# A change to a kernel

A Trainium2 kernel in raw Bass. Each change is traced through the code before it is run; then its result is given, and at the end why.

## The inputs

From the reference program:

~~~python
kernel_name = 'mk_gnn_preln_d2_gnn_r8_b52c8a'
~~~

The reference program's inputs, by name, type and shape:

~~~text
x: float32 [6250, 128]
src: int32 [106250]
dst: int32 [106250]
edge_attr_128: float32 [106250, 128]
edge_weight: float32 [106250]
L0_gnn_W_msg: float32 [384, 128]
L0_gnn_W_self: float32 [128, 128]
L1_gnn_W1_l: float32 [128, 128]
L1_gnn_b1_l: float32 [128]
L1_gnn_W1_r: float32 [128, 128]
L1_gnn_W2_l: float32 [128, 128]
L1_gnn_b2_l: float32 [128]
L1_gnn_W2_r: float32 [128, 128]
~~~

## The kernel

This version passes the check below. Parts that the changes do not touch are left out, as marked.

~~~python
from contextlib import ExitStack
import numpy as np
import concourse.bass as bass
from concourse import mybir
from concourse.alu_op_type import AluOpType as ALU
F32 = mybir.dt.float32
I32 = mybir.dt.int32
F32R = mybir.dt.float32r
BF16 = mybir.dt.bfloat16
U8 = mybir.dt.uint8
ACT = mybir.ActivationFunctionType
AX = mybir.AxisListType
N = 6250
E = 106250
D = 128
NB = 49
NP = NB * 128
NT = 831
EP = NT * 128
NV = 277
PADN = 6252
FAR = 30000
NWC = 13
NCAND = 18
# ... lines 25 to 31 stand in the diff
NDG = 2
# ... lines 33 to 39 stand in the diff
NMW = 32 * (NB - BM)
START0 = 15
G0 = 1
GE = 4
SUB = 8
# ... lines 45 to 51 stand in the diff
MEND = 30
UC = 0.37
UF = 0.3
PACE = 12
# ... lines 56 to 69 left out
NJ = 3
NR = 2
# ... lines 72 to 90 left out
def cand_start(w):
    return int(min(max((68 * w - 1030) // 128, 0), NT - NCAND))
# ... lines 93 to 96 left out
NIDX = 2 * NT + NV + NG
NCHK = KC + NWC * NCAND
def constants():
# ... lines 100 to 113 left out
    for k in range(NWC):
# ... lines 115 to 119 left out
        c[:, CC2 + k] = np.where(t0 == NT - NCAND, NCAND, NCAND - 1)
    return c
def layout(x, src, dst, ea, ew, wm, ws, w1l, b1, w1r, w2l, b2, w2r):
# ... lines 123 to 128 left out
    def fold(a):
        return np.ascontiguousarray(a.reshape(NV, 128, 3).transpose(1, 0, 2).reshape(128, NT))
    p = np.arange(128)
    chk = np.zeros((128, NCHK), np.int32)
    chk[:, KA:KA + 832] = dstf[(NT * p)[:, None] + np.arange(832)[None]]
    chk[:, KB:KB + 831] = dstf[(NT * p)[:, None] + 128 + np.arange(831)[None]]
# ... lines 135 to 144 left out
    idx = np.zeros((128, NIDX), np.int32)
    idx[:, 0:NT] = fold(srcp)
    idx[:, NT:2 * NT] = fold(dstp)
    idx[:, 2 * NT:2 * NT + NV] = b3[None]
    b3p = np.concatenate([b3, b3[-1:].repeat(4 * NG - NV)])
    idx[:, 2 * NT + NV:2 * NT + NV + NG] = b3p.reshape(NG, 4).T[p // 32]
    return {
        "x": np.concatenate([x, np.zeros((NP - N, D), np.float32)]),
        "ea": np.concatenate([ea, np.zeros((pad, D), np.float32)]),
# ... lines 154 to 157 left out
        "dsr": dstp.reshape(NT, 128),
        "rec": np.ascontiguousarray(np.stack([srcf, dstf], 1).reshape(-1, 1)),
        "eww": np.concatenate([ewp, np.zeros(256, np.float32)]).reshape(-1, 1),
        "wts": np.concatenate([ws, wm[0:D], wm[D:2 * D], wm[2 * D:], w1l.T, w1r.T, w2l.T, w2r.T], 1),
        "bia": np.ascontiguousarray(np.broadcast_to(np.concatenate([b1, b2])[None], (128, 2 * D))),
    }
def build(nc, A, out):
    ctx = ExitStack()
    def sb(name, shape, dt, where=ctx):
        return where.enter_context(nc.sbuf_tensor(name, shape, dt))
# ... lines 168 to 171 left out
    h_d = dram("h_d", (NP, D), F32)
    x1_d = dram("x1_d", (NP, D), F32)
# ... lines 174 to 178 left out
    g1_d = dram("g1_d", (NP, D), F32)
    g2_d = dram("g2_d", (NP, D), F32)
    r1_d = dram("r1_d", (NP, D), F32)
    r2_d = dram("r2_d", (NP, D), F32)
    with ctx:
        ps = [ctx.enter_context(nc.psum_tensor(f"ps{i}", [128, 512], F32)) for i in range(4)]
        pc = ctx.enter_context(nc.psum_tensor("pc", [128, 4, 512], F32))
        con = sb("con", [128, NCON], F32)
        idx = sb("idx", [128, NT], I32)
        ew = sb("ew", [128, NT], F32)
        W = sb("W", [128, 8, D], F32)
        bia = sb("bia", [128, 2, D], F32)
        flag = sb("flag", [1, 4], I32)
# ... lines 192 to 194 left out
        ve = sb("ve", [128, 2, 7], F32)
        sd = sb("sd", [128, 2, 7], F32)
        rs = sb("rs", [128, 2, 7], F32)
        nm = sb("nm", [128, 2, 7], F32)
# ... lines 199 to 204 stand in the diff
        wv = sb("wv", [128, 64], F32)
        vt = sb("vt", [128, 1], F32)
        pos = sb("pos", [128, 2, NWC], I32)
        invc = sb("invc", [128, NB], F32)
        drel = sb("drel", [128, NT], F32)
        OH = sb("OH", [128, 2, NCOV, 128], F32)
        ht = sb("ht", [128, 3, 128], F32)
        hT = sb("hT", [128, 2, 128], F32)
        rt = sb("rt", [128, 2, 128], F32)
        rowid = sb("rowid", [128, NG], F32)
        def scope(*shapes):
            with ExitStack() as part:
                return [sb(n, shape, dt, part) for n, shape, dt in shapes]
        hi, = scope(("hi", [128, NB, D], F32R))
        H = sb("H", [128, NB, D], F32)
        rows, rcm, win, wdl, wky = scope(
            ("rows", [128, NWC, 128], I32), ("rcm", [128, NWC, 128], F32), ("win", [128, NWC, 256], I32),
            ("wdl", [128, NWC, 128], F32), ("wky", [128, NWC, 128], F32))
        lo, Ut, sp7 = scope(("lo", [128, NB, D], F32R), ("Ut", [128, NU, 4, QG, 128], U8), ("sp7", [128, 2, 7, D], F32))
        Cb = sb("Cb", [128, 2, NB, 128], U8)
        Jt = sb("Jt", [128, NJ, 8, 196], BF16)
# ... lines 226 to 232 stand in the diff
            ("chk", [128, NCHK], I32), ("ck1", [128, 832], F32), ("ck2", [128, 832], I32), ("ck3", [128, 832], I32),
            ("cnd", [128, NWC, NCAND], F32))
        mxs, sms, lns, Kt, Dg, Sg, Pg, gT, aT, ut, xe, x2, rl, vs = scope(
            ("mxs", [128, NB], F32), ("sms", [128, NB], F32), ("lns", [128, NB], F32), ("Kt", [128, NK, 4, 512], F32R), ("Dg", [128, NDG, 12, D], F32), ("Sg", [128, NDG, 12, 32], F32),
            ("Pg", [128, NPR, D], F32), ("gT", [128, 2, D], F32), ("aT", [128, 2, 512], F32),
            ("ut", [128, 2, D], F32), ("xe", [128, 2, D], F32), ("x2", [128, 4, 4, D], F32), ("rl", [128, 4, 4, D], F32),
            ("vs", [128, NVS, VB, D], F32))
        slo = ExitStack()
        sdt = sb("sdt", [128, 2], I32, slo)
        swt = sb("swt", [128, 1], F32, slo)
        sdf = sb("sdf", [128, 1], F32, slo)
        sR = sb("sR", [128, 258], F32, slo)
        sdg = sb("sdg", [128, 128], F32, slo)
        sel = sb("sel", [128, 128], F32, slo)
        stp = sb("stp", [128, 128], F32, slo)
        sfm = sb("sfm", [128, 4], F32, slo)
        sid = sb("sid", [128, 1], I32, slo)
# ... lines 250 to 258 left out
        wp = sb("wp", [128, 3, NMW, 2], BF16)
        Dt = sb("Dt", [128, ND, 12, 257], F32)
        Sw = sb("Sw", [128, ND, 12, 32], F32)
        Pt = sb("Pt", [128, NPR, 257], F32)
        AB = sb("AB", [128, 2, 257], F32)
        Tb = sb("Tb", [128, 2, 384], F32)
        xt = sb("xt", [128, 3, 128], F32)
        x1 = sb("x1", [128, 3, 128], F32)
        tt = sb("tt", [128, 2, 128], F32)
        keyT = sb("keyT", [128, NB * 32, 2], BF16)
# ... lines 269 to 276 stand in the diff
        s_lw = sem("s_lw")
        s_xc = [sem(f"s_xc{i}") for i in range(7)]
        s_c1 = sem("s_c1")
# ... lines 280 to 294 left out
        def link(e, ins):
            chain[0] += 1
            ins.then_inc(s_dc, 1)
            e.wait_ge(s_dc, chain[0])
# ... lines 299 to 303 left out
        def common_sp(e):
# ... lines 305 to 308 left out
            e.dma_start(idx[:, :], A["idx"][:, 0:NT]).then_inc(s_li, 16)
            e.dma_start(dix[:, :], A["idx"][:, NT:NIDX]).then_inc(s_li, 16)
            e.dma_start(ew[:, :], A["ew"]).then_inc(s_li, 16)
            e.dma_start(W[:, :, :], A["wts"].rearrange("p (k f) -> p k f", f=D)).then_inc(s_lw, 16)
            e.dma_start(bia[:, :, :], A["bia"].rearrange("p (k f) -> p k f", f=D)).then_inc(s_lw, 16)
# ... lines 314 to 316 left out
        def common_dve(e):
# ... lines 318 to 322 left out
            link(e, e.tensor_tensor(cnd[:, :, :], cand, thr.unsqueeze(2).broadcast_to([128, NWC, NCAND]), ALU.is_lt))
            link(e, e.tensor_reduce(cnt[:, :], cnd[:, :, :], AX.X, ALU.add))
            link(e, e.scalar_tensor_tensor(c1f[:, :], cnt[:, :], -1.0, con[:, CT0:CT0 + NWC], ALU.add, ALU.add))
            link(e, e.tensor_scalar(c1f[:, :], c1f[:, :], 0.0, None, ALU.max))
# ... lines 327 to 329 left out
            e.scalar_tensor_tensor(wv[:, 26:29], chk[:, KL:KL + 3], -31.0, chk[:, KF:KF + 3], ALU.add, ALU.is_gt)
            e.tensor_tensor(wv[:, 29:30], chk[:, KG:KG + 1], con[:, CLB:CLB + 1], ALU.is_lt)
            e.tensor_tensor(wv[:, 30:31], chk[:, KH:KH + 1], con[:, CUB:CUB + 1], ALU.is_gt)
            link(e, e.tensor_tensor(ck1[:, 0:831], chk[:, KA:KA + 831], chk[:, KA + 1:KA + 832], ALU.is_gt))
            e.tensor_reduce(wv[:, 31:32], ck1[:, 0:831], AX.X, ALU.add)
            e.tensor_scalar(ck2[:, 0:831], chk[:, KA:KA + 831], 2, None, ALU.arith_shift_right)
            link(e, e.tensor_scalar(ck3[:, 0:831], chk[:, KB:KB + 831], 2, None, ALU.arith_shift_right))
            link(e, e.tensor_tensor(ck1[:, 0:831], ck2[:, 0:831], ck3[:, 0:831], ALU.is_equal))
            link(e, e.tensor_reduce(wv[:, 32:33], ck1[:, 0:831], AX.X, ALU.add))
            e.tensor_reduce(vt[:, :], wv[:, 0:33], AX.X, ALU.add).then_inc(s_v, 1)
            def stats(c):
# ... lines 341 to 344 left out
                link(e, last)
                for b in range(7):
                    last = e.bn_aggr(mv[:, i, b, :], st[:, i, b, :])
                link(e, last)
                e.tensor_scalar(ve[:, i, :], mv[:, i, :, 1], EPS, None, ALU.add).then_inc(s_ve, 1)
            def scale(c):
                i = c % 2
                e.wait_ge(s_sq, c + 1)
                link(e, e.reciprocal(rs[:, i, :], sd[:, i, :]))
                link(e, e.tensor_tensor(tm[:, i, :], rs[:, i, :], rs[:, i, :], ALU.mult))
                link(e, e.tensor_tensor(tm[:, i, :], tm[:, i, :], ve[:, i, :], ALU.mult))
                link(e, e.tensor_scalar(tm[:, i, :], tm[:, i, :], -0.5, 1.5, ALU.mult, ALU.add))
                if c >= 2:
                    e.wait_ge(s_ln, c - 1)
                link(e, e.tensor_tensor(rs[:, i, :], rs[:, i, :], tm[:, i, :], ALU.mult))
# ... lines 360 to 362 left out
            for c in range(7):
# ... lines 364 to 369 left out
                if c == 3:
                    e.wait_ge(s_rf, 16 * NWC)
                    link(e, e.tensor_tensor(rcm[:, :, :], rows[:, :, :],
                                            thr.unsqueeze(2).broadcast_to([128, NWC, 128]), ALU.is_lt))
                    link(e, e.tensor_reduce(cnt[:, :], rcm[:, :, :], AX.X, ALU.add))
# ... lines 375 to 414 left out
        def turns():
# ... lines 416 to 458 left out
            def mm(o, n, lhs, rhs, start, stop):
                return ("pe", lambda e, b: e.matmul(ps[3][:, o:o + n], lhs, rhs, start=start, stop=stop,
                                                    skip_group_check=True))
# ... lines 462 to 525 left out
        def general(me):
            def run(e):
                if me in ("sp", "pool"):
                    e.wait_ge(s_hst, 16 * 7)
                if me == "pool":
                    e.wait_ge(s_wf, 16 * (NWC + NKW))
                if me == "pe":
                    e.wait_ge(s_lw, 32)
                if me == "dve":
                    e.wait_ge(s_wf, 16 * (NWC + NKW))
# ... lines 536 to 538 left out
                def body(g, n, steps, i):
                    for s, (who, f) in enumerate(steps):
                        if who == me:
# ... lines 542 to 545 left out
                            if who == "pool":
                                ins.then_inc(s_pd[g], 16)
                                own = sum(w == "pool" for w, _ in steps)
                                nth = sum(w == "pool" for w, _ in steps[:s + 1])
                                e.wait_ge(s_pd[g], i * (16 * own) + 16 * nth)
# ... lines 551 to 573 left out
        def task(name, **parts):
            for who, part in parts.items():
                for i, f in enumerate(part if isinstance(part, list) else [part]):
# ... lines 577 to 584 left out
        NGP = final[BM - 1] + 1
        GQ0 = first[BM]
# ... lines 587 to 596 left out
        s_one, s_sw, s_p1, s_pe, s_oh, s_p2, s_ab, s_tr, s_tb, s_li0, s_rd, s_x1, s_q2, s_r2 = [
            sem(n) for n in ("s_one", "s_sw", "s_p1", "s_pe", "s_oh", "s_p2", "s_ab", "s_tr", "s_tb", "s_li0", "s_rd",
                             "s_x1", "s_q2", "s_r2")]
        s_iv, s_tab, s_tt, s_te, s_cn, s_cr, s_jr, s_cm, s_ce, s_sq1, s_q1, s_qe, s_mm = [
            sem(n) for n in ("s_iv", "s_tab", "s_tt", "s_te", "s_cn", "s_cr", "s_jr", "s_cm", "s_ce", "s_sq1", "s_q1",
                             "s_qe", "s_mm")]
        s_t1, s_t2, s_t3, s_t4, s_t5, s_t6, s_t7 = [sem(f"s_t{i}") for i in range(1, 8)]
        s_h, s_pt, s_pv, s_pr, s_pq = [sem(n) for n in ("s_h", "s_pt", "s_pv", "s_pr", "s_pq")]
        reader = {}
        def hand(bank, reads, value):
            before = reader.get(bank)
            reader[bank] = (reads, value)
            def wait(e):
                if before:
                    e.wait_ge(*before)
            return wait
        def group_tiles(g):
            return min(12, NT - 12 * g)
        def stored(e, ring, turns_):
            n = len(ring)
            for k in range(n):
                mine = [m for m in turns_ if m % n == k]
                if mine:
                    e.wait_ge(ring[k], 16 * (max(mine) // n + 1))
        def slots(e):
            e.wait_ge(s_li, 48)
            base = dix[:, NT:NT + NV]
            e.tensor_tensor(drel[:, :].rearrange("p (v j) -> p v j", j=3),
                            dix[:, 0:NT].rearrange("p (v j) -> p v j", j=3),
# ... lines 626 to 632 stand in the diff
        def windows(e):
            T = [128, NWC, 128]
            e.wait_ge(s_wf, 16 * (NWC + NKW))
            w = win[:, :, :].rearrange("p k (s two) -> p k s two", two=2)
            link(e, e.tensor_tensor(wdl[:, :, :], w[:, :, :, 1], thr.unsqueeze(2).broadcast_to(T), ALU.subtract))
            for j in range(4):
                link(e, e.tensor_scalar(wky[:, :, :], wdl[:, :, :], float(j), None, ALU.is_equal))
                link(e, e.tensor_reduce(cnq[:, :, j], wky[:, :, :], AX.X, ALU.add))
            e.sem_inc(s_cn, 1)
            link(e, e.tensor_scalar(wky[:, :, :], wdl[:, :, :], 3.0, 512.0, ALU.is_gt, ALU.mult))
            link(e, e.tensor_tensor(wdl[:, :, :], wdl[:, :, :], wky[:, :, :], ALU.add))
            link(e, e.tensor_scalar(rows[:, :, :], w[:, :, :, 0], 7, 2, ALU.arith_shift_right,
                                    ALU.logical_shift_left))
            link(e, e.tensor_tensor(wdl[:, :, :], wdl[:, :, :], rows[:, :, :], ALU.add))
            link(e, e.tensor_scalar(rows[:, :, :], w[:, :, :, 0], 127, None, ALU.bitwise_and))
            link(e, e.tensor_copy(wky[:, :, :], rows[:, :, :]))
# ... lines 649 to 654 left out
        def flip_tables(i):
            src, dst = ((wdl, keyT), (wky, remT))[i % 2]
            k0 = 4 * (i // 2)
            n = min(4, NWC - k0)
            bank = hand(2, s_te, i + 1)
            def pe(e):
                if i == 0:
                    e.wait_ge(s_tab, 1)
                bank(e)
# ... lines 664 to 672 left out
        def flip_weights():
            bank = hand(2, s_te, 9)
            def pe(e):
                bank(e)
                for k in range(NKW):
                    last = e.transpose(ps[2][:, 128 * k:128 * k + 128], wwin[:, k, :], ident)
                last.then_inc(s_tt, 1)
            def dve(e):
                o = 32 * BM - 128 * KW
                T = [128, NMW, 2]
                e.wait_ge(s_tt, 9)
                link(e, e.tensor_copy(wp[:, 0, :, :], ps[2][:, o:o + NMW].unsqueeze(2).broadcast_to(T)))
                link(e, e.tensor_tensor(wre[:, :], ps[2][:, o:o + NMW], wp[:, 0, :, 0], ALU.subtract))
                e.sem_inc(s_te, 1)
                link(e, e.tensor_copy(wp[:, 1, :, :], wre[:, :].unsqueeze(2).broadcast_to(T)))
                link(e, e.tensor_tensor(wre[:, :], wre[:, :], wp[:, 1, :, 0], ALU.subtract))
                link(e, e.tensor_copy(wp[:, 2, :, :], wre[:, :].unsqueeze(2).broadcast_to(T)))
            task("flip_weights", pe=pe, dve=dve)
        def flip_counts():
            bank = hand(2, s_iv, 1)
            def pe(e):
                e.wait_ge(s_cr, 32)
                bank(e)
                e.transpose(ps[2][:, 0:NB], cn49[:, :], ident[0:NB, 0:NB]).then_inc(s_tt, 1)
            def dve(e):
                e.wait_ge(s_tt, 10)
                link(e, e.tensor_scalar(invc[:, :], ps[2][:, 0:NB], 1.0, None, ALU.max))
                e.sem_inc(s_iv, 1)
                link(e, e.reciprocal(invc[:, :], invc[:, :]))
# ... lines 702 to 707 left out
        def slot_weights(e, S, s, g):
            n = group_tiles(g)
            T = [128, n, 32]
            link(e, e.tensor_tensor(S[:, s, 0:n, :], con[:, CI32:CI32 + 32].unsqueeze(1).broadcast_to(T),
                                    drel[:, 12 * g:12 * g + n].unsqueeze(2).broadcast_to(T), ALU.is_equal))
            return e.tensor_tensor(S[:, s, 0:n, :], S[:, s, 0:n, :],
                                   ew[:, 12 * g:12 * g + n].unsqueeze(2).broadcast_to(T), ALU.mult)
# ... lines 715 to 735 left out
        def level1(g):
            s = g % ND
            nw = group_tiles(g) // 3
            bank = hand(0, s_pe, g + 1)
# ... lines 740 to 752 left out
            def act(e):
# ... lines 754 to 758 left out
                e.activation(Pt[0:32 * nw, g % NPR, :], ps[0][0:32 * nw, 0:257], ACT.Copy).then_inc(s_pe, 1)
# ... lines 760 to 771 left out
        def level1_q(x):
# ... lines 773 to 775 left out
            bank = hand(0, s_qe, x + 1)
            def pe(e):
                e.wait_ge(s_eq[s], 64 * (x // 2) + 16 * nw)
                e.wait_ge(s_sq1, x + 1)
                bank(e)
                for j in range(3):
                    for i in range(nw):
                        t = 3 * i + j
                        last = e.matmul(ps[0][32 * i:32 * i + 32, 0:129], Sq[:, s, t, :], Dq[:, s, t, :],
                                        start=(j == 0), stop=(j == 2), skip_group_check=True)
                last.then_inc(s_q1, 1)
            def act(e):
                e.wait_ge(s_q1, x + 1)
                gone = [b for b in range(BM, NB) if first[b] <= g - NPQ]
# ... lines 790 to 795 left out
        def block_sum(b):
# ... lines 797 to 799 left out
            bank = hand(1, s_ab, n + 1)
            width, off = (257, 0) if b < BM else (129, 128)
            def rows_in(g):
                return 32 * (group_tiles(g) // 3)
            def dve(e):
                if n >= 2:
                    e.wait_ge(s_p2, n - 1)
                for i, g in enumerate(gs):
                    r = rows_in(g)
                    last = e.tensor_scalar(OH[0:r, n % 2, i, :], iota[0:r, :], 128.0 * b, rowid[0:r, g:g + 1],
                                           ALU.add, ALU.is_equal)
                last.then_inc(s_oh, 1)
            def pe(e):
                e.wait_ge(s_oh, n + 1)
                if b < BM:
# ... lines 815 to 817 left out
                bank(e)
                for i, g in enumerate(gs):
                    r = rows_in(g)
                    rhs = Pt[0:r, g % NPR, :] if b < BM else Pq[0:r, (g - GQ0) % NPQ, :]
# ... lines 822 to 824 left out
            def act(e):
                e.wait_ge(s_p2, n + 1)
                if n >= 2:
                    e.wait_ge(s_tr, n - 1)
                    e.wait_ge(s_rd, n - 1)
                e.activation(AB[:, n % 2, off:257], ps[1][:, 0:width], ACT.Copy).then_inc(s_ab, 1)
            def sp(e):
                if n >= 3:
                    e.wait_ge(s_rd, n - 2)
                e.dma_start(xt[:, n % 3, :], A["x"][128 * b:128 * b + 128, :]).then_inc(s_xt[n % 3], 16)
            task("block_sum", dve=dve, pe=pe, act=act, sp=sp)
        flipped = set()
        def block_flip(b):
            flipped.add(b)
            n = seq[b]
            bank = hand(1, s_tb, n + 1)
            if b >= BM:
                hand(2, s_tb, n + 1)
            def pe(e):
# ... lines 844 to 846 left out
                bank(e)
                for o, t in enumerate((AB[:, n % 2, 0:128], AB[:, n % 2, 128:256], H[:, b, :])):
                    if o or b < BM:
                        last = e.transpose(ps[1][:, 128 * o:128 * o + 128], t, ident)
                last.then_inc(s_tr, 1)
            def act(e):
                if n >= 2:
                    e.wait_ge(s_li0, n - 1)
                if b >= BM:
                    e.wait_ge(s_mm, 7 * (b - BM + 1))
# ... lines 857 to 860 left out
                    e.wait_ge(s_tr, n + 1)
                    e.activation(Tb[:, n % 2, :], ps[1][:, 0:384], ACT.Copy).then_inc(s_tb, 1)
            task("block_flip", pe=pe, act=act)
# ... lines 864 to 892 stand in the diff
            def variance(e):
                e.wait_ge(s_t2, n + 1)
                e.bn_aggr(mv[:, i, 0, :], st[:, i, 0, :]).then_inc(s_t3, 1)
            def shifted(e):
# ... lines 897 to 899 left out
                e.tensor_scalar(ve[:, i, 0:1], mv[:, i, 0, 1:2], EPS, None, ALU.add).then_inc(s_x1, 1)
            def sp(e):
                e.wait_ge(s_x1, n + 1)
                e.dma_start(x1_d[128 * b:128 * b + 128, :], x1[:, n % 3, :]).then_inc(s_xs[n % 3], 16)
# ... lines 904 to 908 left out
            task("block_mix", pe=pe, dve=[product, add, moments, variance, shifted], sp=[sp], act=[act])
        def block_norm(b):
# ... lines 911 to 921 left out
            def newton2(e):
                e.wait_ge(s_t5, n + 1)
                e.tensor_scalar(tm[:, i, 0:1], tm[:, i, 0:1], -0.5, 1.5, ALU.mult, ALU.add).then_inc(s_t6, 1)
# ... lines 925 to 931 left out
            def act(e):
                e.wait_ge(s_r2, n + 1)
                slot_free(e, n)
                e.activation(ht[:, n % 3, :], x1[:, n % 3, :], ACT.Relu, bias=nm[:, i, 0:1], scale=rs[:, i, 0:1])\
# ... lines 936 to 942 left out
        def give(L, b):
            m = len(turn_of)
            turn_of[L, b] = m
            bank = hand(1, s_pv, m + 1)
            def pe(e):
                e.wait_ge(s_h, m + 1)
                bank(e)
                e.transpose(ps[1][:, 384:512], ht[:, m % 3, :], ident).then_inc(s_pt, 1)
            def act(e):
# ... lines 952 to 954 left out
                if m >= 2:
                    e.wait_ge(s_pr, m - 1)
                e.activation(hT[:, m % 2, :], ps[1][:, 384:512], ACT.Copy).then_inc(s_pv, 1)
# ... lines 958 to 974 stand in the diff
            task("give_r", pe=pe, dve=dve, sp=sp)
        plain_blocks = list(range(BG))
# ... lines 977 to 986 stand in the diff
        def every(t, n):
            t = t.rearrange("p (c two) -> p c two", two=2)
            return t.unsqueeze(1).broadcast_to([128, n, t.shape[1], 2])
# ... lines 990 to 997 stand in the diff
                R = Rt[:, i // 2 % NR, :, :]
# ... lines 999 to 1025 stand in the diff
                    e.wait_ge(s_ce, t - 1)
                for j in range(4):
                    w = 4 * v + j
                    dst = pc[:, 2 * (t % 2) + j // 2, 256 * (j % 2):256 * (j % 2) + 196]
                    J = Jt[:, i % NJ, w, :]
                    own = Rt[:, i // 2 % NR, w + 8 * (i % 2), :]
                    if mine:
                        e.matmul(dst, own, J, start=True, stop=False)
                        e.matmul(dst, RW[:, m % 2, 0, w, :], J, start=False, stop=False)
                        last = e.matmul(dst, RW[:, m % 2, 1, w, :], J, start=False, stop=True)
                    else:
                        last = e.matmul(dst, own, J, start=True, stop=True)
                last.then_inc(s_cm, 1)
            def act(e):
                if i % 4 == 0 and not mine and n >= 2:
                    e.wait_ge(s_cs[n % 2], 16 * (n // 2))
                e.wait_ge(s_cm, t + 1)
                if mine and b > BM:
                    e.wait_ge(s_mm, 7 * (b - BM))
                o = 32 * (k % 4) + 16 * v
                dst = Mt[:, :, o:o + 16] if mine else Cb[:, n % 2, :, o:o + 16]
                src = pc[:, 2 * (t % 2):2 * (t % 2) + 2, :].rearrange("p x (w c) -> p (x w) c", c=256)[:, :, 0:196]
                e.activation(dst.rearrange("p q (w d) -> p w q d", d=4),
                             src.rearrange("p w (q d) -> p w q d", d=4), ACT.Copy).then_inc(s_ce, 1)
            def sp(e):
                e.wait_ge(s_ce, t + 1)
                e.dma_start(c_d[b], Cb[:, n % 2, :, :]).then_inc(s_cs[n % 2], 16)
            if i % 4 == 3 and v == 1 and not mine:
# ... lines 1054 to 1056 left out
        def all_counts(e):
            for k in range(2):
                e.wait_ge(s_cs[k], 16 * len(range(k, BG, 2)))
        def weigh(b, j):
            bank = hand(2, s_iv, 1) if j == 0 else None
# ... lines 1062 to 1068 stand in the diff
                    last = e.matmul(ps[2][:, 0:128], H[:, q, :], Mt[:, q, :], start=(q == 0), stop=(q == NB - 1))
                last.then_inc(s_mm, 1)
            task("weigh", pe=pe)
        stages = (block_sum, block_flip, block_mix, block_norm, lambda b: give(0, b), lambda b: give_r(0, b))
        s_u = [sem(f"s_u{i}") for i in range(NU)]
        s_s7 = [sem(f"s_s7{i}") for i in range(2)]
        s_gg = [sem(f"s_gg{i}") for i in range(NDG)]
        s_rl = [sem(f"s_rl{i}") for i in range(4)]
        s_xl = [sem(f"s_xl{i}") for i in range(4)]
        s_out = [sem(f"s_out{i}") for i in range(2)]
        s_ka, s_kv, s_dm, s_hl, s_hv, s_ge, s_ll, s_y, s_mx, s_ex, s_lg, s_v2, s_o = [
            sem(n) for n in ("s_ka", "s_kv", "s_dm", "s_hl", "s_hv", "s_ge", "s_ll", "s_y", "s_mx", "s_ex", "s_lg",
                             "s_v2", "s_o")]
# ... lines 1082 to 1088 stand in the diff
        odd = BG % 4
        chunks = [list(range(b, b + 4)) for b in range(odd, BG, 4)]
        if odd:
            chunks.insert(1, list(range(odd)))
# ... lines 1093 to 1095 left out
        groups = list(range(first[BG], NG)) if BG < NB else []
# ... lines 1097 to 1116 left out
        def cast(t):
# ... lines 1118 to 1120 left out
            def go(e):
                if t < NK:
                    e.wait_ge(s_p1, NGP)
                e.wait_ge(s_u[i % NU], 16 * (i // NU + 1))
                if t >= NK:
                    e.wait_ge(s_dm, t - NK + 1)
                dst = Kt[:, t % NK, 0:q1 - q0, 0:128 * n].rearrange("p q (b d) -> p q b d", d=128)
# ... lines 1128 to 1146 left out
        def split(L, x):
# ... lines 1148 to 1150 left out
            def free(e):
                e.wait_ge(s_s7[n % 2], 16 * (n // 2 + 1))
                if L == 0:
                    e.wait_ge(s_tr, max(seq[b] for b in range(7 * j, 7 * j + 7)) + 1)
                    e.wait_ge(s_mm, 7 * (NB - BM))
                else:
                    e.wait_ge(s_dm, 2 * (NI - NQG + QO[0].index(j) + 1))
# ... lines 1158 to 1166 left out
        def dense(t):
# ... lines 1168 to 1173 left out
            def pe(e):
# ... lines 1175 to 1177 left out
                if x == 0 and t % 2 == 0:
                    if k == 0:
                        e.wait_ge(s_ce, len(parts))
                    if k >= 2:
                        e.wait_ge(s_ge, k - 1)
                for j in range(q0, q1):
                    q = QG * qg + j
                    for part in (hi, lo):
                        last = e.matmul(pc[:, k % 2, 0:n], part[:, q, :], Kt[:, t % NK, j - q0, 0:n],
# ... lines 1187 to 1191 left out
        def take(k):
            n = 128 * len(chunks[k % NCK])
            def dve(e):
# ... lines 1195 to 1197 left out
                e.tensor_copy(aT[:, k % 2, 0:n], pc[:, k % 2, 0:n]).then_inc(s_ge, 1)
            task("take", dve=dve)
        def gather(L, x):
# ... lines 1201 to 1204 left out
            T = [128, n, 32]
            def pool(e):
# ... lines 1207 to 1211 left out
                if z >= NDG:
                    e.wait_ge(s_g1, z - NDG + 1)
# ... lines 1214 to 1217 left out
            def dve(e):
# ... lines 1219 to 1221 left out
                if z >= NDG:
                    e.wait_ge(s_g1, z - NDG + 1)
# ... lines 1224 to 1233 left out
        def gather1(L, x):
# ... lines 1235 to 1238 left out
            bank = hand(0, s_ge1, z + 1)
# ... lines 1240 to 1248 left out
            def act(e):
# ... lines 1250 to 1255 left out
                elif L == 1:
                    e.wait_ge(s_g2, NB - BG)
                e.activation(Pg[0:32 * nw, x % NPR, :], ps[0][0:32 * nw, 0:D], ACT.Copy).then_inc(s_ge1, 1)
            task("gather1", pe=pe, act=act)
        gll = {}
        def gather_sum(L, b):
# ... lines 1262 to 1275 left out
            bank = hand(1, s_gv, y + 1)
            def pe(e):
                e.wait_ge(s_go2, y + 1)
                e.wait_ge(s_ge1, L * NGG + groups.index(final[b]) + 1)
# ... lines 1280 to 1285 left out
            def act(e):
# ... lines 1287 to 1289 left out
                e.activation(gT[:, y % 2, :], ps[1][:, 0:D], ACT.Copy).then_inc(s_gv, 1)
# ... lines 1291 to 1295 left out
        def load_terms(L, bs, kind):
# ... lines 1297 to 1303 left out
            def sp(e):
# ... lines 1305 to 1307 left out
                if n < 2 and L == 0:
                    e.wait_ge(s_p2, NB)
                    e.wait_ge(s_mm, 7 * (NB - BM))
                b0, b1 = 128 * bs[0], 128 * bs[-1] + 128
                e.dma_start(rl[:, slot, 0:len(bs), :], blocks((r1_d, r2_d)[L][b0:b1, :])).then_inc(s_rl[slot], 16)
                if L == 1:
                    e.dma_start(x2[:, slot, 0:len(bs), :], blocks(x1_d[b0:b1, :])).then_inc(s_xl[slot], 16)
# ... lines 1315 to 1317 left out
        def apply_w(L, b):
            m = nll[0]
            nll[0] += 1
            mine = m - L * NB
# ... lines 1322 to 1335 left out
            def pe(e):
# ... lines 1337 to 1340 left out
                if m == 0:
                    e.wait_ge(s_ce, len(parts))
                if m >= 2:
                    e.wait_ge(s_y, m - 1)
                e.matmul(p, lhs, W[:, 4 + 2 * L, :], start=True, stop=True).then_inc(s_ll, 1)
            def dve(e):
                e.wait_ge(s_ll, m + 1)
                e.wait_ge(s_rl[slot], count_r)
                if m >= 2:
                    if L == 0:
                        e.wait_ge(s_h, NB + m - 1)
                    else:
                        e.wait_ge(s_h, 2 * NB)
                        if mine >= 2:
                            e.wait_ge(s_ex, mine - 1)
                ins = e.scalar_tensor_tensor(u, p, invc[:, b:b + 1], rl[:, slot, o, :], ALU.mult, ALU.add)
                if L == 0:
                    ins.then_inc(s_y, 1)
                else:
                    ins.then_inc(s_y, 1)
                    e.wait_ge(s_y, m + 1)
                    e.tensor_reduce(mxs[:, b:b + 1], u, AX.X, ALU.max, negate=True).then_inc(s_mx, 1)
                    e.wait_ge(s_xl[slot], count_x)
                    e.wait_ge(s_mx, mine + 1)
                    v, w = divmod(mine, VB)
                    if v >= NVS and w == 0:
                        e.wait_ge(s_out[v % NVS], 16 * vplan_dmas[v - NVS])
                    e.scalar_tensor_tensor(vs[:, v % NVS, w, :], u, mxs[:, b:b + 1], x2[:, slot, o, :],
                                           ALU.add, ALU.add).then_inc(s_v2, 1)
            def act(e):
# ... lines 1371 to 1375 left out
                else:
                    e.wait_ge(s_mx, mine + 1)
                    if mine >= 2:
                        e.wait_ge(s_ex, mine - 1)
                    e.activation(xe[:, mine % 2, :], u, ACT.Exp, bias=mxs[:, b:b + 1],
                                 accum_out=sms[:, mine:mine + 1]).then_inc(s_ex, 1)
# ... lines 1382 to 1385 left out
        def finish_log(v):
            m0, m1 = VB * v, min(VB * v + VB, NB)
            def act(e):
                e.wait_ge(s_ex, m1)
                e.activation(lns[:, m0:m1], sms[:, m0:m1], ACT.Ln).then_inc(s_lg, 1)
            task("finish_log", act=act)
        def finish(v):
# ... lines 1393 to 1400 left out
            vplan_dmas[v] = len(runs) + (vplan_dmas[v - NVS] if v >= NVS else 0)
            def dve(e):
                e.wait_ge(s_lg, v + 1)
                e.wait_ge(s_v2, m1)
                for m in range(m0, m1):
                    last = e.tensor_scalar(vs[:, v % NVS, m - m0, :], vs[:, v % NVS, m - m0, :], lns[:, m:m + 1], None,
                                           ALU.subtract)
                last.then_inc(s_o, 1)
            def sp(e):
                e.wait_ge(s_o, v + 1)
                for o, b, n in runs:
                    if b == NB - 1:
                        e.dma_start(out[128 * b:N, :], vs[0:N - 128 * b, v % NVS, o, :]).then_inc(s_out[v % NVS], 16)
                    else:
                        e.dma_start(blocks(out[128 * b:128 * (b + n), :]), vs[:, v % NVS, o:o + n, :])\
                            .then_inc(s_out[v % NVS], 16)
# ... lines 1417 to 1439 left out
        def after_w(L, b):
# ... lines 1441 to 1444 left out
            elif len(vplan) % VB == 0 or len(vplan) == NB:
# ... lines 1446 to 1449 left out
        def take_group(L, x):
            gather1(L, x)
            if x + NDG < NGG:
                gather(L, x + NDG)
            for b in range(BG, NB):
# ... lines 1455 to 1481 left out
        def extra_for(b):
            while nq[0] <= final[b] - GQ0:
                x = nq[0]
                nq[0] += 1
                if x == 0:
                    extra.append(lambda: load_q(0))
                    extra.append(lambda: load_q(1))
                extra.append(lambda x=x: (level1_q(x), load_q(x + 2) if x + 2 < NGQ else None))
            for j in range(7):
                extra.append(lambda j=j: weigh(b, j))
            extra.append(lambda: ready.append(b))
        def more():
            if any(b >= BM and b not in flipped for b in list(seq) + ready):
                for _ in range(SPACE):
                    tick()
# ... lines 1497 to 1503 stand in the diff
        for g in range(NGP):
            for u in range(SUB):
                if u == 0:
# ... lines 1507 to 1509 left out
                    ready += [b for b in range(BM) if final[b] == g]
                if g == 1 and u == 1:
                    flip_counts()
                part = (g - G0 + (u + 1) / SUB) / (NGP - GE - G0)
# ... lines 1514 to 1520 stand in the diff
                    while extra and mine:
                        more()
                    count(done[1])
                    done[1] += 1
# ... lines 1525 to 1531 stand in the diff
                advance(99)
                if g == NGP - 4 and u == 0:
                    for i in range(NU):
                        load_counts(i)
# ... lines 1536 to 1544 left out
        assert done == [len(octs), len(parts)] and not extra
        def tail_step():
# ... lines 1547 to 1549 left out
            else:
                for x in range(min(NDG, NGG)):
# ... lines 1552 to 1556 left out
        casts_to(NK - 1)
        line.append(tail_step)
        for L in range(2):
# ... lines 1560 to 1562 left out
            for c in range(NCK):
                k = L * NCK + c
                for qg in range(NQG):
# ... lines 1566 to 1576 left out
                    for t in (2 * i, 2 * i + 1):
                        casts_to(t + NK)
# ... lines 1579 to 1595 left out
            if L == 0:
# ... lines 1597 to 1601 left out
                for x in range(min(NDG, NGG)):
# ... lines 1603 to 1605 left out
        assert nll[0] == 2 * NB and nfin[0] == (NB + VB - 1) // VB
        def direct(me):
            def run(e):
# ... lines 1609 to 1611 left out
                if me == "sp":
                    for v in (nfin[0] - 2, nfin[0] - 1):
                        e.wait_ge(s_out[v % NVS], 16 * vplan_dmas[v])
# ... lines 1615 to 1649 left out
~~~

## The check

Each version is built for the chip and then run in the instruction-level simulator with its race detector on. The run must end, and the outputs must be finite and agree with the reference within bounds. A version can fail by a data race, a semaphore race, a deadlock, NaN or inf, wrong values, a read of memory that it has not written, or a refusal by the build. The simulator fills memory that was never written with NaN and refuses most reads of bytes that still belong to an earlier tile.

## Change 1, to the kernel above

~~~diff
--- before.py
+++ after.py
@@ -25,7 +25,7 @@
 NG = 70
 EPS = 1e-5
 ND = 3
-NPR = 8
+NPR = 7
 NCOV = 6
 NU = 3
 NK = 4
@@ -33,7 +33,7 @@
 NVS = 2
 VB = 8
 BG = 38
-BM = 39
+BM = 36
 NPQ = 6
 KW = BM // 4
 NKW = 13 - KW
@@ -45,7 +45,6 @@
 SPE = 4
 LEAD = 1
 GAPS = (5, 5, 6, 4, 4, 6)
-MFIRST = 1
 EVERY = 3
 SPACE = 3
 WM = 1.5
@@ -199,6 +198,7 @@
         tm = sb("tm", [128, 2, 7], F32)
         ident = con[:, CI:CI + 128]
         iota = con[:, CIO:CIO + 128]
+        ip = ps[3][:, :].bitcast(BF16)[:, 0:196]
         cnt = sb("cnt", [128, NWC], F32)
         c1f = sb("c1f", [128, NWC], F32)
         c1i = sb("c1i", [128, NWC], I32)
@@ -226,7 +226,6 @@
         Rt = sb("Rt", [128, NR, 16, 128], BF16)
         RW = sb("RW", [128, 2, 2, 8, 128], BF16)
         Sq = sb("Sq", [128, 2, 12, 32], F32)
-        i196 = sb("i196", [128, 196], BF16)
         cn49 = sb("cn49", [NB, 128], F32)
         cnq = sb("cnq", [128, NWC, 4], F32)
         chk, ck1, ck2, ck3, cnd = scope(
@@ -269,8 +268,8 @@
         remT = sb("remT", [128, NB * 32, 2], BF16)
         Dq = sb("Dq", [128, 2, 12, 129], F32)
         Pq = sb("Pq", [128, NPQ, 129], F32)
-        dix, wwin, wre = scope(("dix", [128, NIDX - NT], I32), ("wwin", [128, NKW, 128], F32),
-                               ("wre", [128, NMW], F32))
+        dix, wwin, wre, i196 = scope(("dix", [128, NIDX - NT], I32), ("wwin", [128, NKW, 128], F32),
+                                     ("wre", [128, NMW], F32), ("i196", [128, 196], BF16))
         Mt = sb("Mt", [128, NB, 128], F32)
         s_ld = sem("s_ld")
         s_li = sem("s_li")
@@ -626,7 +625,8 @@
                             base.unsqueeze(2).broadcast_to([128, NV, 3]), ALU.subtract)
             e.tensor_scalar(rowid[:, :], dix[:, NT + NV:NT + NV + NG], con[:, CP32:CP32 + 1], None, ALU.add)
             e.tensor_copy(i196[:, 0:128], iota)
-            e.tensor_scalar(i196[:, 128:196], iota[:, 0:68], 128.0, None, ALU.add)
+            link(e, e.tensor_scalar(i196[:, 128:196], iota[:, 0:68], 128.0, None, ALU.add))
+            e.tensor_copy(ps[3][:, 0:98], i196[:, :].bitcast(F32))
             e.memset(Dq[:, :, :, 128:129], 1.0)
             link(e, e.memset(Dt[:, :, :, 256:257], 1.0))
             e.sem_inc(s_one, 1)
@@ -864,29 +864,29 @@
         def block_mix(b):
             n = seq[b]
             i = n % 2
-            bank = hand(3, s_rd, n + 1)
+            bank = hand(0, s_rd, n + 1)
             def pe(e):
                 if n == 0:
                     e.wait_ge(s_lw, 32)
                 e.wait_ge(s_tb, n + 1)
                 bank(e)
                 T = Tb[:, i, :]
-                e.matmul(ps[3][:, 0:256], T[:, 256:384], W[:, 0:2, :].rearrange("p k f -> p (k f)"), start=True,
+                e.matmul(ps[0][:, 0:256], T[:, 256:384], W[:, 0:2, :].rearrange("p k f -> p (k f)"), start=True,
                          stop=False, skip_group_check=True)
-                e.matmul(ps[3][:, 0:128], T[:, 0:128], W[:, 2, :], start=False, stop=False, skip_group_check=True)
-                e.matmul(ps[3][:, 0:128], T[:, 128:256], W[:, 3, :], start=False, stop=True, skip_group_check=True)\
+                e.matmul(ps[0][:, 0:128], T[:, 0:128], W[:, 2, :], start=False, stop=False, skip_group_check=True)
+                e.matmul(ps[0][:, 0:128], T[:, 128:256], W[:, 3, :], start=False, stop=True, skip_group_check=True)\
                     .then_inc(s_li0, 1)
             def product(e):
                 e.wait_ge(s_li0, n + 1)
                 e.wait_ge(s_xt[n % 3], 16 * (n // 3 + 1))
-                e.scalar_tensor_tensor(tt[:, i, :], ps[3][:, 128:256], AB[:, i, 256:257], xt[:, n % 3, :],
+                e.scalar_tensor_tensor(tt[:, i, :], ps[0][:, 128:256], AB[:, i, 256:257], xt[:, n % 3, :],
                                        ALU.mult, ALU.add).then_inc(s_t1, 1)
             def add(e):
                 e.wait_ge(s_t1, n + 1)
                 if n >= 3:
                     e.wait_ge(s_xs[n % 3], 16 * (n // 3))
                     e.wait_ge(s_h, n - 2)
-                e.tensor_tensor(x1[:, n % 3, :], tt[:, i, :], ps[3][:, 0:128], ALU.add).then_inc(s_rd, 1)
+                e.tensor_tensor(x1[:, n % 3, :], tt[:, i, :], ps[0][:, 0:128], ALU.add).then_inc(s_rd, 1)
             def moments(e):
                 e.wait_ge(s_rd, n + 1)
                 e.bn_stats(st[:, i, 0, :], x1[:, n % 3, :]).then_inc(s_t2, 1)
@@ -958,17 +958,18 @@
             task("give", pe=pe, act=act)
         def give_r(L, b):
             m = turn_of[L, b]
-            bank = hand(3, s_pq, m + 1)
+            o = (0, 3)[L]
+            bank = hand(o, s_pq, m + 1)
             def pe(e):
                 e.wait_ge(s_pv, m + 1)
                 bank(e)
-                e.matmul(ps[3][:, 256:384], hT[:, m % 2, :], W[:, 5 + 2 * L, :], start=True, stop=True)\
+                e.matmul(ps[o][:, 256:384], hT[:, m % 2, :], W[:, 5 + 2 * L, :], start=True, stop=True)\
                     .then_inc(s_pr, 1)
             def dve(e):
                 e.wait_ge(s_pr, m + 1)
                 if m >= 2:
                     e.wait_ge(s_rr[m % 2], 16 * (m // 2))
-                e.tensor_tensor(rt[:, m % 2, :], ps[3][:, 256:384], bia[:, L, :], ALU.add).then_inc(s_pq, 1)
+                e.tensor_tensor(rt[:, m % 2, :], ps[o][:, 256:384], bia[:, L, :], ALU.add).then_inc(s_pq, 1)
             def sp(e):
                 e.wait_ge(s_pq, m + 1)
                 e.dma_start((r1_d, r2_d)[L][128 * b:128 * b + 128, :], rt[:, m % 2, :]).then_inc(s_rr[m % 2], 16)
@@ -977,10 +978,10 @@
         order = []
         for i in range(NB - BM):
             take_ = plain_blocks[MEND * i // (NB - BM):MEND * (i + 1) // (NB - BM)]
-            order += [BM + i] + take_ if MFIRST else take_ + [BM + i]
-        order += plain_blocks[MEND:]
-        octs = [4 * b + o for b in order for o in range(4)]
-        count_blocks = [b for b in order if b < BG]
+            order += [(BM + i, True)] + [(b, False) for b in take_]
+        order += [(b, False) for b in plain_blocks[MEND:]]
+        octs = [(4 * b + o, own) for b, own in order for o in range(4)]
+        count_blocks = [b for b, own in order if not own]
         parts = [(i, v) for i in range(len(octs)) for v in range(2)]
         def pairs(t):
             return t.rearrange("p w (c two) -> p w c two", two=2)
@@ -990,8 +991,7 @@
         def each(t, n):
             return t.unsqueeze(2).broadcast_to([128, t.shape[1], n, 2])
         def hot(i):
-            k = octs[i]
-            mine = k >= 4 * BM
+            k, mine = octs[i]
             def dve(e):
                 if i == 0:
                     e.wait_ge(s_te, 8)
@@ -999,27 +999,26 @@
                 if i % 2 == 0:
                     if i >= 2 * NR:
                         e.wait_ge(s_cm, 2 * (i - 2 * NR + 2))
-                    link(e, e.tensor_tensor(pairs(R), every(i196[:, 0:128], 16), each(remT[:, 8 * k:8 * k + 16, :], 64),
+                    link(e, e.tensor_tensor(pairs(R), every(ip[:, 0:128], 16), each(remT[:, 8 * k:8 * k + 16, :], 64),
                                             ALU.is_equal))
                 if mine:
                     m = k - 4 * BM
                     if m >= 2:
-                        e.wait_ge(s_cm, 2 * (octs.index(k - 2) + 1))
+                        e.wait_ge(s_cm, 2 * (octs.index((k - 2, True)) + 1))
                     own = R[:, 8 * (i % 2):8 * (i % 2) + 8, :]
                     for part, to in ((1, RW[:, m % 2, 0, :, :]), (2, RW[:, m % 2, 1, :, :]), (0, own)):
                         e.tensor_tensor(pairs(to), pairs(own), each(wp[:, part, 8 * m:8 * m + 8, :], 64), ALU.mult)
                 if i >= NJ:
                     e.wait_ge(s_cm, 2 * (i - NJ + 1))
-                e.tensor_tensor(pairs(Jt[:, i % NJ, :, :]), every(i196[:, :], 8), each(keyT[:, 8 * k:8 * k + 8, :], 98),
+                e.tensor_tensor(pairs(Jt[:, i % NJ, :, :]), every(ip, 8), each(keyT[:, 8 * k:8 * k + 8, :], 98),
                                 ALU.is_equal).then_inc(s_jr, 1)
             task("hot", dve=dve)
         def count(t):
             i, v = parts[t]
-            k = octs[i]
+            k, mine = octs[i]
             b = k // 4
-            mine = b >= BM
             m = k - 4 * BM
-            n = count_blocks.index(b) if b < BG else None
+            n = None if mine else count_blocks.index(b)
             def pe(e):
                 e.wait_ge(s_jr, i + 1)
                 if t >= 2:
@@ -1062,7 +1061,7 @@
             def pe(e):
                 if j == 0:
                     bank(e)
-                    e.wait_ge(s_ce, 2 * (octs.index(4 * b + 3) + 1))
+                    e.wait_ge(s_ce, 2 * (octs.index((4 * b + 3, True)) + 1))
                     if b == BM:
                         e.wait_ge(s_ln, 7)
                 for q in range(7 * j, 7 * j + 7):
@@ -1082,7 +1081,7 @@
         s_sg, s_g1, s_ge1, s_go2, s_g2, s_gv = [
             sem(n) for n in ("s_sg", "s_g1", "s_ge1", "s_go2", "s_g2", "s_gv")]
         NQG = NB // QG
-        late_q = [(BM - 1) // 7]
+        late_q = list(range((BM - 6) // 7, (BM - 1) // 7 + 1))
         QO = [[q for q in range(NQG) if q not in late_q] + late_q]
         last_q = sorted(set(b // 7 for b in range(BG - 4, BG)))
         QO.append([q for q in range(NQG) if q not in last_q] + last_q)
@@ -1497,7 +1496,7 @@
                 advance(1)
             else:
                 extra.pop(0)()
-        weight = [WM if octs[i] >= 4 * BM else 1.0 for i, v in parts]
+        weight = [WM if octs[i][1] else 1.0 for i, v in parts]
         weight = [sum(weight[:t + 1]) for t in range(len(parts))]
         for _ in range(8):
             tick()
@@ -1514,7 +1513,7 @@
                 k = sum(x <= part * weight[-1] for x in weight) if part > 0 else 0
                 while done[1] < k:
                     i = parts[done[1]][0]
-                    mine = octs[i] >= 4 * BM
+                    mine = octs[i][1]
                     while done[0] < min(i + 1 + LEAD, len(octs)):
                         hot(done[0])
                         done[0] += 1
@@ -1525,7 +1524,7 @@
                     tick()
                     advance(99)
                     if done[1] % 8 == 0 and mine:
-                        extra_for(octs[i] // 4)
+                        extra_for(octs[i][0] // 4)
                 if extra and (g * SUB + u) % EVERY == 0:
                     more()
                 tick()
~~~

### Trace

1. Diff in order.
 - `NPR` 8→7: rings `Pt`, `Pg`.
 - `BM` 39→36: `NMW`, `wp`, `wre`, `KW`, `NGP`, `GQ0`.
 - `MFIRST` goes.
 - `ip` is a bf16 view of PSUM `ps[3]`.
 - `i196` moves into the scope that `Mt` reuses.
 - `slots` links the second `i196` write and copies it to `ps[3][:, 0:98]`.
 - `block_mix` moves from bank 3 to bank 0.
 - `give_r` uses bank 0 for L=0 and bank 3 for L=1.
 - `octs` holds `(k, own)` pairs; `hot`, `count`, `weigh`, `weight` and `extra_for` follow.
 - `hot` reads `ip`.
 - `late_q` becomes a range.

2. Constants. `KW` = 36//4 = 9, as 39//4 was, so `NKW` = 4. `NMW` = 32·13 = 416. In `flip_weights`, `o = 32 * BM - 128 * KW` = 0, and the slice 0:416 lies inside the 512 columns that the four transposes write. `wp[:, part, 8*m:8*m+8, :]` has m up to 4·48+3−144 = 51, so it ends at 416. The indices fit.

3. Space. `i196` leaves the persistent run (−392 B), `wp` grows from 3840 to 4992 B (+1152), and `Pt` shrinks from 8224 to 7196 B (−1028): −268 B ahead of the last scope. That scope holds `dix` 4712, `wwin` 2048, `wre` 1664 and `i196` 392, or 8816 B, under `Mt`'s 25088 B. The total does not grow.

4. Does `Mt` overwrite `i196` too early? `Mt` takes the scope's bytes, and ACT writes it in `count` after `s_cm`. The matmul before that waits for `s_jr`, which `hot` increments on DVE. `slots` reads `i196` only in `e.tensor_copy(ps[3][:, 0:98], ...)`, and the later `link(e, e.memset(Dt...))` waits on DVE behind it. `hot` reads the PSUM copy. The read therefore precedes `s_jr`, and `s_jr` precedes the `Mt` write.

5. Is the copy exact and legal? It writes 98 fp32 words, a 4-byte dtype, to PSUM. The pairs are bf16 integers 2j and 2j+1; the high half is at least 1 and at most 195, so each word is a normal fp32 and no NaN pattern appears. The added link covers `i196[:, 128:196]` and the unlinked 0:128 copy before it. `hot` reads bf16 from PSUM; the Trainium skill's PSUM page allows reads of any dtype at element alignment, and one tensor input from PSUM per VectorE instruction. The other input, `remT` or `keyT`, is in SBUF.

6. Does anything overwrite `ps[3][:, 0:98]` before the last `hot`? `block_mix` has left the bank, and `give_r` for L=0 uses `ps[0]`. `mm` writes `ps[3]`, but it belongs to `turns`, whose place is partly left out; `general` and `direct` appear as separate paths. `give_r` for L=1 writes columns 256:384, which could collide with a DVE read of the bank. Its PE waits for `s_pv`, thus for layer 0's `apply_w`; the first of those waits `s_ce >= len(parts)`, and every part follows the `s_jr` of its `hot`. All `ip` reads have finished.

7. Bank 0 now serves `level1`, `level1_q`, `block_mix`, `give_r` (L=0) and `gather1`. `hand` makes each PE user wait for the previous user's reader. First trip: a `block_mix` after `level1(g)` waits `s_pe >= g+1`; the next `level1` waits `s_rd >= n+1`. `product` reads `ps[0]` before `add`, and `add` waits `s_t1`, so `s_rd` covers both reads. `give_r` ends with `s_pq`, its only read. Each printed PE body opens and closes its accumulation group, so a `start=True` that clears the bank's bits finds no open group.

8. Can these waits form a cycle? `level1` may now wait on `add`, which DVE issues after `hot` work. `hot(i)` waits for `s_cm` up to 2(i−2), and with `LEAD = 1` the counts through i−2 are queued before `hot(i)`. `add` also waits `s_xs` and `s_h` of block n−3, three turns older. If `task` keeps creation order, every wait points backwards. The placement of later list parts is in lines left out; the printed lines give no cycle.

9. Blocks 36 and 37 now appear twice. `order` starts with (36, True), then plain 0 and 1; the middle trip i = 6 gives (42, True) with plain 13 to 15; after (48, True) with plain 27 to 29 the tail is plain 30 to 37, so `octs` has 4·51 = 204 entries. Each block gives four, so an even i has an even k and `remT[:, 8k:8k+16]` covers the pair. For the own copy `R` is scaled in place; for the plain copy it is rebuilt at that pair's even i after `s_cm >= 2(i−2·NR+2)`. `octs.index((k-2, True))` finds the own entry. `count_blocks` has 38 entries in order 0 to 37, so `Cb`'s n%2 and `all_counts`' range(k, 38, 2) agree. `weigh` waits on the own entry's parts.

10. `Pt` ring. A block spans at most `NCOV = 6` groups, and seven slots hold them. The wait before `Pt[..., g % NPR, :]` is in omitted lines; the `level1_q` sibling uses `first[b] <= g - NPQ`, which is parametric. A block with first = g−7 has final ≤ g−2, so its sum becomes ready before `level1(g)`.

11. Moved aliases. If the tail scope and `wp` share a base, `Dg` at 33356..45644 overlaps `Dt` and `Sw`, having earlier also reached `Pt`; `Sg` at 45644..48716 now reaches `Sw`'s end as well as `Pt`. The last `block_sum` on `Pt` stands behind every plain `level1` on PE, so a guard adequate for `Pt` covers `Sw` also. `aT` now touches the end of `Pt`; its write follows dense matmuls, which PE runs after all block sums. `wp` under `Kt` is read by own `hot`s, all before the last plain counts stored to `c_d`; the guard in `load_counts` is left out.

12. `late_q` = range(30//7, 35//7+1) = [4, 5]. `QO[0]` is [0, 1, 2, 3, 6, 4, 5], a permutation of seven, and `split` looks j up with `.index`.

13. Forecast: no certain fault is found. The riskiest new access is DVE's bf16 read of `ps[3]` in `hot`, closed by the link after the copy and by L=0 work leaving that bank. What remains is possible ordering trouble on bank 0 or in ring guards that are not printed. A pass is the likelier result.

Verdict before the run: it passes the check (chance of passing: 75 in 100).

### Result

The version failed with a data race.

~~~text
RaceCondition: Single-core race (core 0)
WRITE(sp7) without proper synchronization with prior op WRITE(Kt) which is Activation instruction #857, but this WRITE is only synchronized with Activation instructions through #855. The current op is SDMA packets on HWDGE queue of SP (qSPDynamicHW) engines 0,1,2,3,4,5,6,7,8,9,10,11,12,13,14,15 (#504 on engine 0).
Prior Instruction I-4080 : ACT Activation wait:S[s_dm]>=5 out=[dt.float32r@Kt_set:[[8192, 128], [1, 2048]]] in=[dt.uint8@Ut_set+3584:[[10752, 128], [128, 4], [896, 4], [1, 128]], 0, 1, 0] func=ActivationFunctionType.Copy  update:S[s_ka]++1
Current Instruction I-1059 :  SP DMACopy wait:S[s_hv]>=4 out=[dt.float32@sp7_set+896:[[1792, 128], [128, 7], [1, 128]]] in=[dt.float32@g1_d_set+458752:[[128, 128], [16384, 7], [1, 128]]] queue=qSPDynamicHW mode=Copy oob_is_err=True cce_op=AluOpType.bypass single_packet=False ant_dge_precooked=True  update:S[s_s71]+=16
~~~

## Trying a fix

The message names a DMA into `sp7`'s second slot (`s_hv>=4`) and the ACT cast into `Kt` slot 0 (`s_dm>=5`), unordered. Both scopes reuse bytes. From the base of `lo`, `sp7` ends at 25088 + 10752 + 7168 = 43008. `Cb`, `Jt`, `Rt`, `RW`, `Sq`, `cn49` and `cnq` end at 42128; `mxs`, `sms` and `lns` bring `Kt` to 42716. With `i196`'s 392 B in that run it began at 43108. Moving `i196` therefore caused a 292 B overlap. At least that much must stand before `Kt`. `xe` (1024 B) serves: its only printed writer is layer 1's `Exp`, whose `accum_out=sms` already lay under `sp7` in the passing kernel. A wait would tie loads to casts; restoring `i196` would lengthen the persistent run.

~~~diff
--- before.py
+++ after.py
@@ -232,8 +232,8 @@
             ("chk", [128, NCHK], I32), ("ck1", [128, 832], F32), ("ck2", [128, 832], I32), ("ck3", [128, 832], I32),
             ("cnd", [128, NWC, NCAND], F32))
-        mxs, sms, lns, Kt, Dg, Sg, Pg, gT, aT, ut, xe, x2, rl, vs = scope(
-            ("mxs", [128, NB], F32), ("sms", [128, NB], F32), ("lns", [128, NB], F32), ("Kt", [128, NK, 4, 512], F32R), ("Dg", [128, NDG, 12, D], F32), ("Sg", [128, NDG, 12, 32], F32),
+        mxs, sms, lns, xe, Kt, Dg, Sg, Pg, gT, aT, ut, x2, rl, vs = scope(
+            ("mxs", [128, NB], F32), ("sms", [128, NB], F32), ("lns", [128, NB], F32), ("xe", [128, 2, D], F32), ("Kt", [128, NK, 4, 512], F32R), ("Dg", [128, NDG, 12, D], F32), ("Sg", [128, NDG, 12, 32], F32),
             ("Pg", [128, NPR, D], F32), ("gT", [128, 2, D], F32), ("aT", [128, 2, 512], F32),
-            ("ut", [128, 2, D], F32), ("xe", [128, 2, D], F32), ("x2", [128, 4, 4, D], F32), ("rl", [128, 4, 4, D], F32),
+            ("ut", [128, 2, D], F32), ("x2", [128, 4, 4, D], F32), ("rl", [128, 4, 4, D], F32),
             ("vs", [128, NVS, VB, D], F32))
         slo = ExitStack()
~~~

`Kt` now begins at 43740, 732 B past `sp7`, and the scope's size is unchanged. `Kt` to `ut` shift by 1024 B; `Dg` again reaches `Pt` by 60 B, `gT` reaches `AB` and `ut` reaches `xt`, pairings that the passing kernel also had. `x2`, `rl` and `vs` stay put. The shifted pairings look guarded; the remaining risk is a second fault in the new order or in bank 0. Chance of passing: 84 in 100.

The patched version passed the check.

The patched version passed, which confirms that the clash was one of addresses; it was not run on a chip. The patch cures the fault by placement: it adds no wait and gives up no part of the change. `xe` now lies over the last 292 bytes of `sp7` and, if the tail scope and `wp` share a base, over bytes near the start of `wp`. Its one printed write comes late, in layer 1, but parts of `apply_w` and the lines that load `sp7` are left out, so the safety of that placement rests on the check as well. The byte counts are unpadded.

## Why change 1 failed

The deciding rule comes from the code and the message (the load of `sp7` is in lines left out; the message shows its wait, `s_hv>=4`): the waits of `sp7` and of `Kt` cover each buffer's own ring slots, so neither orders one buffer against the other. Before the change only disjoint addresses protected them, with 100 bytes to spare.

A chip is likely harmed too (not run): the load can overwrite cast counts before the matmul reads them, or the cast the loaded rows before the split.

The trace in hindsight. Step 3 stopped too early, at "The total does not grow", which is true but not enough. It treated −392 B as safe because only growth was feared; a shrinking run moves every later buffer down onto whatever else occupies those addresses. Step 11 compared the tail scope with `wp`, `Dt`, `Sw` and `Pt`, and no step placed it against `lo, Ut, sp7`, although `split` waits `s_s7` and `cast` waits `s_u` and `s_dm` in the same dense phase. Step 13 then named the PSUM read as riskiest; the patched version keeps that read and passes.

Step 8 also has a wrong number: for own octets, `e.wait_ge(s_cm, 2 * (octs.index((k - 2, True)) + 1))` reaches 2(i−1), not 2(i−2). The counts it needs, through octet i−2, are queued earlier, so its conclusion stands. The step 11 figures recount correctly, but do not touch the fault.

To carry over. When a buffer is removed, resized or moved in a stack of overlaid scopes, recompute the byte range of each buffer whose address changes against every overlay that reaches those addresses and is not ordered against it by waits, not just the total size.
